# A change to a kernel

A Trainium2 kernel in raw Bass. Each change is traced through the code before it is run; then its result is given, and at the end why.

## The inputs

The reference program's inputs, by name, type and shape:

~~~text
L0_attn_x: float32 [8, 512, 128]
L0_attn_Wq: float32 [128, 128]
L0_attn_bq: float32 [128]
L0_attn_Wk: float32 [128, 8]
L0_attn_bk: float32 [8]
L0_attn_Wv: float32 [128, 8]
L0_attn_bv: float32 [8]
L0_attn_Wo: float32 [128, 128]
L0_attn_bo: float32 [128]
L0_ffn_Wqkv: float32 [6, 128, 3072]
L0_ffn_q_scale: float32 [6, 64]
L0_ffn_k_scale: float32 [6, 64]
L0_ffn_Wo: float32 [6, 1024, 128]
L0_ffn_ln_g: float32 [6, 128]
L0_ffn_ln_b: float32 [6, 128]
L0_ffn_W1: float32 [6, 128, 682]
L0_ffn_b1: float32 [6, 682]
L0_ffn_W2: float32 [6, 341, 128]
L0_ffn_b2: float32 [6, 128]
~~~

## The kernel

This version passes the check below. Parts that the changes do not touch are left out, as marked.

~~~python
from contextlib import ExitStack
import numpy as np
import concourse.bass as bass
from concourse.bass import OrderedEngineSet
from concourse import mybir
from concourse.alu_op_type import AluOpType as ALU
ACT = mybir.ActivationFunctionType
AX = mybir.AxisListType
F32 = mybir.dt.float32
F32R = mybir.dt.float32r
BF16 = mybir.dt.bfloat16
I32 = mybir.dt.int32
P = 128
B, S, D = 8, 512, 128
TILES = S // P
MQA_H, MQA_D = 16, 8
DEPTH, H, DH = 6, 16, 64
INNER = H * DH
WINDOW = 32
FF = int(D * 4 * 2 / 3)
FC = -(-FF // P)
FR = FF - (FC - 1) * P
BIAS_ROW = 96
# ... lines 24 to 27 left out
L2_EPS2 = 1e-24
# ... lines 29 to 33 left out
def rotary_tables():
# ... lines 35 to 39 left out
    power = ((t - S // 2) / np.float32(WINDOW // 2)).astype(np.float32)
    scale = np.power(base[None, :].astype(np.float64), power[:, None].astype(np.float64))
    cos, sin = np.cos(freqs.astype(np.float64)), np.sin(freqs.astype(np.float64))
    both = lambda a, b: np.concatenate([a, b], -1)
# ... lines 44 to 49 left out
PER_GROUP = MQA_H // GROUPS
# ... lines 51 to 79 left out
def piece_of(i):
    kind, layer, k = SPLITS[i]
    slot, turn = i % len(PIECES), i // len(PIECES)
    n = INNER // 2 if kind == "qkv" else FF
    return kind, layer, k, slot, turn, slice(slot * (INNER // 2), slot * (INNER // 2) + n)
def mqa_stage(nc, c, semaphore, weights, x_in, credits, ready, kept, of_layer, tables_in, residual):
    with ExitStack() as ctx:
# ... lines 87 to 108 left out
        kT = [sb(f"a_kT{p}", [P, PER_GROUP, S], F32R) for p in range(2)]
# ... lines 110 to 126 left out
        no_rows, bias_done, zeroed, selected, padded, v_ones = sem("no_rows"), sem("bias"), sem("zeroed"), sem("selected"), sem("padded"), sem("v_ones")
# ... lines 128 to 144 left out
        def _(sp):
# ... lines 146 to 164 left out
            for n in range(1, P // WINDOW):
                rows = slice(n * WINDOW, (n + 1) * WINDOW)
                for mask in ("mask_win", "mask_first"):
                    sp.dma_start(c[mask][rows, :], c["mask_win"][0:WINDOW, :]).then_inc(spread, 16)
            for k in range(4):
                sp.dma_start(tables[:, k, :, :], tables_in[k].rearrange("(t p) d -> p t d", p=P)).then_inc(tables_loaded, 16)
            def load_split(i):
# ... lines 172 to 175 left out
                else:
                    in_ = of_layer["W1"][layer, :, k * FF:(k + 1) * FF]
# ... lines 178 to 211 left out
            sp.wait_ge(spread, 16 * 2 * (P // WINDOW - 1))
            sp.wait_ge(stored, 16 * B)
        @block.gpsimd
        def _(pool):
# ... lines 216 to 225 left out
            nc.gpsimd.memset(ka[:, :, :, 25:26].bitcast(F32), -1.0).then_inc(padded, 1)
# ... lines 227 to 265 left out
            def spread_keys(b, i):
                pool.wait_ge(k_flat_done, b + 1)
                at_least(pool, st_full, 3 * MQA_H * (b - 1))
                nc.gpsimd.tensor_scalar(kT[b % 2][:, i, :], k_flat[:, :], own_rows[:, i:i + 1], None,
# ... lines 270 to 296 left out
            for n, b, h in steps():
# ... lines 298 to 311 left out
                elif n == -AHEAD:
                    for mask in ("mask_win", "mask_first"):
                        own = c[mask][0:WINDOW, :].rearrange("p (h k) -> p h k", k=2 * WINDOW)
                        if mask == "mask_win":
                            pool.wait_ge(zeroed, 2)
                        select(own, [[0, 8], [1, 2 * WINDOW]], ALU.is_ge, 0, MASKED, -1)
                        pool.wait_ge(selected, step[0])
                        select(own, [[0, 8], [-1, 2 * WINDOW]], ALU.is_ge, WINDOW, MASKED, 1)
                        pool.wait_ge(selected, step[0])
                    select(own, [[0, 8], [1, 2 * WINDOW]], ALU.is_ge, -WINDOW, MASKED, 0)
# ... lines 322 to 351 left out
        def _(pe):
# ... lines 353 to 361 left out
            def scores(m, qt, fill):
                b, g, i = m // MQA_H, m % MQA_H // PER_GROUP, m % PER_GROUP
                out, keys = score[fill % 2], kT[b % 2]
# ... lines 365 to 377 left out
            def scoresT(n, k):
# ... lines 379 to 383 left out
                for kt in PROB_BANKS[k]:
                    width = S - kt * P
                    last = nc.tensor.matmul(scoreT[k][:, at:at + width], kT[b % 2][:, i, kt * P:(kt + 1) * P],
# ... lines 387 to 590 left out
        def _(dve):
# ... lines 592 to 605 left out
            def other_constants():
# ... lines 607 to 610 left out
                nc.vector.memset(c["mask_win"][0:WINDOW, :], 0.0)
                nc.vector.memset(c["mask_first"][0:WINDOW, :], 0.0).then_inc(zeroed, 1)
# ... lines 613 to 704 left out
            for n, b, h in steps():
                if n == FIRST_STEP:
# ... lines 707 to 709 left out
                    dve.wait_ge(padded, 1)
# ... lines 711 to 745 left out
QKV = 3 * INNER
PAIRS = H // 2
HALF = PAIRS // 2
KEYS = 2 * WINDOW
WINDOWS = P // WINDOW
PART = {"q": 0, "k": 1, "v": 2}
HALVES = S // (2 * P)
PER = TILES // HALVES
HS = PER * P
STEPS = B * HALVES
LEAD = 2
G_COL, B_COL = 2 * FC, 2 * FC + 1
# ... lines 758 to 773 left out
NEXT_WEIGHTS = {
# ... lines 775 to 778 left out
    "SP": {(-2, "VM:1"): "Tq", (-1, "VM:0"): "Tk", (2, "VM:0"): "FC F2"},
# ... lines 780 to 796 left out
RELEASE = {"Tq": ("q_T", 1), "Tk": ("k_T", 1), "X": ("pT", 1), "V": ("oT", 1), "W": ("x_mid", 1),
           "mean": ("centred", 1), "var": ("xn", 1), "GG": ("gelu", FC), "AA": ("gated", FC),
# ... lines 799 to 805 left out
    found, at = {}, 0
# ... lines 807 to 814 left out
    return next(at for _, n, at in tokens("PE") if n == name and (at - t) % PER == 0)
def steps_of(engine, at=None, begin=0, end=None):
    steps = []
    if at == -LEAD:
        steps += [((piece,), None, "", 0) for piece in ("FC", "F2") if engine == "SP"]
    if at == -LEAD and engine == "SP":
        steps.append((("LO",), None, "", 0))
    for token, name, t in tokens(engine):
        tile = None if at is None else (PER * at + t if name not in FFN else PER * (at - LAG))
        if end is None and at is not None and at >= STEPS - HALVES:
            pieces = NEXT_WEIGHTS.get(engine, {}).get((at - STEPS, token), "").split()
            steps += [((piece,), None, "", 1) for piece in pieces]
        if tile is not None and (tile < begin or (end is not None and tile >= end)):
            continue
        if engine == "Act" and name == "EO" and tile is not None and tile % (PER * STEPS) == 0:
            steps.append((("NO",), 0, "", tile // (PER * STEPS)))
        steps.append(((name,), t, token, 0 if tile is None else tile // (PER * STEPS)))
        if tile is None:
            continue
        if (engine, name) == ("SP", "VM") and tile == PER * STEPS + 1 and end is None:
            steps.append((("LO",), t - 2, "", 1))
        if at % STEPS == LAG and end is None and (engine, name) in (("Act", "FSQ"), ("DVE", "FV")):
# ... lines 837 to 839 left out
    at = STEPS - 1
# ... lines 841 to 845 left out
        same = [(t, x) for x, kind, t in tokens(engine) if kind == name and (name in FFN or (int(n) - t) % PER == 0)]
        t, steady = same[0]
        at = int(n) + LAG if name in FFN else (int(n) - t) // PER
        yield at, (name,), t, steady
def layer_events(sem):
# ... lines 851 to 853 left out
    return {
        **each("xs_in", "xs_hi", "xs", "floor", "guess", "norm"), "newton": Events(sem("newton"), 7 * PER, LEAD + 1),
        **each(*(f"{w}_{n}" for w in "qk" for n in ("sums", "added", "ready", "T_full", "T"))),
# ... lines 857 to 861 left out
        "gelu": Events(sem("gelu"), FC, LEAD + 1), "gated": Events(sem("gated"), FC, LEAD + 1),
# ... lines 863 to 866 left out
def layers_stage(nc, c, e, w, prepared, kept, residual, out_dram):
    with ExitStack() as ctx:
# ... lines 869 to 875 left out
        in_lo, in_w1, in_w1_lo = sb("in_lo", [P, QKV]), sb("in_w1", [P, 2, FC * P]), sb("in_w1_lo", [P, 2, FC * P])
        wo = sb("wo", [P, INNER // P, D])
        w1_hi, w1_lo = sb("w1_hi", [P, 2, FC * P], F32R), sb("w1_lo", [P, 2, FC * P], F32R)
        col, w2 = sb("ffn_col", [P, 2 * FC + 2]), sb("w2", [P, FC, D])
        xb = sb("xbb", [P, HS])
        gain, shift = col[:, G_COL:G_COL + 1], col[:, B_COL:B_COL + 1]
        xs, xs_hi, xs_lo = sb("xsb", [P, HS]), sb("xs_hib", [P, HS], F32R), sb("xs_lob", [P, HS], F32R)
        squares = sb("squares", [P, INNER])
        sums, floors, norms = sb("sumsb", [P, 2, 2, H, 2]), sb("floors", [P, 2, 2 * H]), sb("norms", [P, 2, 2 * H])
# ... lines 885 to 887 left out
        kT = sb("kTb", [P, PAIRS, HS])
# ... lines 889 to 894 left out
        weights, attnT = sb("weightsb", [P, PAIRS, 2, KEYS]), sb("attnT", [P, PAIRS, HS])
        xf, xc, fsq = sb("xfb", [P, HS + 1]), sb("xcb", [P, HS]), sb("fsqb", [P, HS])
        xn_hi, xn_lo = sb("xn_hib", [P, HS], F32R), sb("xn_lob", [P, HS], F32R)
        f_var, f_rstd = sb("f_varb", [P, PER]), sb("f_rstdb", [P, PER])
        hidden = sb("hidden", [P, FC, HS])
        proj, score = banks("proj"), banks("score")
        ring = [banks("ring0"), banks("ring1")]
        padded, ready, sp_ready = sem("padded"), sem("pe_ready"), sem("sp_ready")
# ... lines 903 to 906 left out
        p_turns = {w_: sem(f"p_turns_{w_}") for w_ in "qk"}
        written = sem("s_written")
        stat6, stat = sb("o_stat6", [P, 2, TILES, 6]), sb("o_stat", [P, 2, TILES, 2])
        o_var, o_rstd = sb("o_var", [P, 2, TILES]), sb("o_rstd", [P, 2, TILES])
        turned, stats, var_done, rstd_done = sem("o_turned"), sem("o_stats"), sem("o_vard"), sem("o_rstdd")
        normalised, summed, stored, x_loaded = sem("o_normalised"), sem("o_summed"), sem("o_stored"), sem("o_x_loaded")
        AT_ONCE = QKV // S
        block = ctx.enter_context(nc.Block())
        ident, ident_bf, ones = c["ident"], c["ident_bf"], c["ones"]
        xT = c["xT"]
        def wait_tile(eng, name, t, when, k=1):
            base, p = when
            eng.wait_ge(e[name].sem, e[name].at((t + PER * p) * (e[name].per // PER) + k, base))
        def wait_halves(eng, name, t, when):
            wait_tile(eng, name, t, when, 2)
        def heads_half(kind):
            half = "ab".index(kind[0])
            return half, slice(half * INNER // 2, (half + 1) * INNER // 2)
        def wait_half(eng, name, when, k=1):
            base, p = when
            eng.wait_ge(e[name].sem, e[name].at((p - LAG) * e[name].per + k, base))
        def wait_pair(eng, name, t, when, k=1):
            base, p = when
            eng.wait_ge(e[name].sem, e[name].at((p + t // PER) * e[name].per + k, base))
        def residual_of(u):
            b, first, n = UNITS[u]
            if b < AT_ONCE:
                return in_qkv[:, b * S + first * P:b * S + (first + n) * P]
            at = (b - AT_ONCE) * S + first * P
            return in_lo[:, at:at + n * P]
        def turned_of(u):
            return proj[:, u % 2 * 512:u % 2 * 512 + UNITS[u][2] * P]
        def normal_of(u):
            return squares[:, u % 2 * S:u % 2 * S + UNITS[u][2] * P]
        def wait_moved(eng, t, when):
            base, p = when
            moved = e[f"v_moved{t % PER}"]
            eng.wait_ge(moved.sem, moved.at((p + t // PER) * 160 + 160, base))
        def where(b, p, t):
            off, tile = divmod(PER * p + t, TILES)
            return (off % B if b is None else b + off), tile
# ... lines 948 to 953 stand in the diff
                for s_, t, token, ahead in steps_of(name, *place):
                    step(s_, t, token, when, b, layer + ahead if ahead else layer)
            def middle(layer):
                with eng.Fori(LAG, B - 1) as b:
                    base = eng.snap(layer * STEPS + b * HALVES)
                    for p in range(HALVES):
                        cycle((base, p), b, layer)
            for at in range(-LEAD, HALVES * LAG):
                cycle((0, at), None, 0, at)
            one = OrderedEngineSet([eng.engine])
            registers = nc.alloc_registers(f"{name}_layer", engines=one)
            nc.regs_mov(registers, 0)
            nc.br(f"{name}_layer_loop", engines=one)
            with nc.body(f"{name}_layer_loop", valid_engines=one):
                layer = nc.snap(registers, min_val=0, max_val=DEPTH - 2)
                new_layer(layer)
                middle(layer)
                base = eng.snap(layer * STEPS)
                for at in range(STEPS - HALVES, STEPS + HALVES * LAG):
                    if at == STEPS - HALVES:
                        back = nc.engines[eng.engine].mark_branch_hint_location()
                    cycle((base, at), None, layer, at)
                nc.regs_alu(registers, registers, 1, op=mybir.AluOpType.add)
                nc.engines[eng.engine].br_lt(registers, DEPTH - 1, on_true=f"{name}_layer_loop",
                                             on_false=f"{name}_layer_end").branch_hint(back)
            nc.switch_bb(f"{name}_layer_end")
            last_layer()
            middle(DEPTH - 1)
            base = (DEPTH - 1) * STEPS
            for at in range(STEPS - HALVES, STEPS - 1):
                cycle((base, at), None, DEPTH - 1, at, 0, PER * STEPS)
            for at, s_, t, token in last_steps(name):
                step(s_, t, token, (base, at), None, DEPTH - 1)
        def columns_of(x):
            at = PART[x[0]] * INNER + int(x[1]) * (INNER // 2)
            return slice(at, at + INNER // 2)
        def high_done(new):
            return new * 2 + 1
        def low_done(new):
            return new * 2 + 2
        def of_heads(x):
            return x.rearrange("p (h a d) -> p h a d", a=2, d=DH // 2)
        @block.sync
        def _(sp):
            def step(s_, t, token, when, b, new):
                kind = s_[0]
                if kind == "VM":
# ... lines 1001 to 1008 left out
                    for a in range(2):
                        rows = a * KEYS
                        out, in_ = v_win[:, t % 2, :, :, :], v[:, tile, a, :, :]
                        sp.dma_start(out[rows:rows + WINDOW, 0], v[P - WINDOW:P, before, a, :, :]).then_inc(moved, 16)
                        sp.dma_start(out[rows + WINDOW:rows + KEYS, 0], in_[0:WINDOW]).then_inc(moved, 16)
                        for n in range(1, WINDOWS):
                            sp.dma_start(out[rows:rows + KEYS, n], in_[(n - 1) * WINDOW:(n + 1) * WINDOW])\
                                .then_inc(moved, 16)
                elif kind == "LO":
                    if t is not None:
# ... lines 1019 to 1024 left out
                elif kind in ("Tq", "Tk"):
                    w_, j = kind[1], "qk".index(kind[1])
                    wait_halves(sp, f"{w_}_rotated", PER * STEPS - 1 - PER * when[1], when)
                    sp.sem_inc(sp_ready, 1)
                    n = 2 * TILES * DH
                    sp.dma_start(turns[:, 2 * j:2 * j + 2, :, :].rearrange("p k t d -> p (k t d)"),
                                 kept["turns"][bass.ds(new, 1), :, j * n:(j + 1) * n].rearrange("l p n -> (l p) n"))\
                        .then_inc(p_turns[w_], 16)
                else:
                    ffn_weights(kind, t, when, new)
            def ffn_weights(kind, t, when, new):
# ... lines 1036 to 1038 left out
                if kind == "F2":
# ... lines 1040 to 1042 left out
                    sp.dma_start(w2[:, 0:FC - 1, :], w["W2"][one, 0:(FC - 1) * P, :].rearrange("a (c p) n -> p (a c) n", p=P))\
                        .then_inc(p_ffn, 16)
                    sp.dma_start(w2[0:FR, FC - 1, :], w["W2"][one, (FC - 1) * P:FF, :].rearrange("a p n -> (a p) n")).then_inc(p_ffn, 16)
                    sp.dma_start(w2[BIAS_ROW:BIAS_ROW + 1, FC - 1, :], w["b2"][one]).then_inc(p_ffn, 16)
                elif kind == "FC":
# ... lines 1048 to 1050 left out
                    for k in range(2):
                        for j in range(FC):
                            n, first = P if j < FC - 1 else FR, k * FF + j * P
                            sp.dma_start(col[0:n, k * FC + j:k * FC + j + 1],
                                         flat(w["b1"][one, first:first + n]).rearrange("(n a) -> n a", a=1)).then_inc(p_ffn, 16)
                    for at, x in ((G_COL, "ln_g"), (B_COL, "ln_b")):
                        sp.dma_start(col[:, at:at + 1], flat(w[x][one]).rearrange("(n a) -> n a", a=1)).then_inc(p_ffn, 16)
            def load_first_ffn_weights(layer):
                one = bass.ds(layer, 1)
                for k in range(2):
                    sp.dma_start(in_w1[:, k, 0:FF], w["W1"][one, :, k * FF:(k + 1) * FF].rearrange("a k n -> (a k) n"))\
                        .then_inc(w1_loaded, 16)
                sp.dma_start(in_w1_lo[:, :, 0:FF], kept["w1"][one, :, :, :].rearrange("l p k n -> (l p) k n")).then_inc(w1_loaded, 16)
            def new_layer(layer):
                one = bass.ds(layer + 1, 1)
                for x in PIECES:
                    sp.wait_ge(p_qkv[x], low_done(layer))
                sp.sem_inc(sp_ready, 1)
                for k in range(2):
                    half = slice(k * QKV // 2, (k + 1) * QKV // 2)
                    sp.dma_start(in_qkv[:, half], w["Wqkv"][one, :, half].rearrange("a k n -> (a k) n")).then_inc(qkv_loaded, 16)
                    sp.dma_start(in_lo[:, half], kept["qkv"][one, :, half].rearrange("a k n -> (a k) n")).then_inc(qkv_loaded, 16)
                sp.wait_ge(p_w1_hi, layer + 1)
                sp.sem_inc(sp_ready, 1)
                sp.wait_ge(p_w1_lo, layer + 1)
                sp.sem_inc(sp_ready, 1)
                load_first_ffn_weights(layer + 1)
            def last_layer():
                for x in PIECES:
                    sp.wait_ge(p_qkv[x], low_done(DEPTH - 1))
                sp.sem_inc(sp_ready, 1)
                sp.dma_start(in_qkv[:, :].rearrange("p (n d) -> p n d", d=D), residual[:, 0:AT_ONCE * TILES, :])\
                    .then_inc(x_loaded, 16)
                sp.dma_start(in_lo[:, 0:(B - AT_ONCE) * S].rearrange("p (n d) -> p n d", d=D),
                             residual[:, AT_ONCE * TILES:B * TILES, :]).then_inc(x_loaded, 16)
            for x in PIECES:
                sp.sem_inc(p_qkv[x], 2)
            for w_ in "qk":
                sp.sem_inc(p_turns[w_], 16)
            sp.wait_ge(padded, 3)
            load_first_ffn_weights(0)
            run(sp, "SP", step, new_layer, last_layer)
            for u, (b, first, n) in enumerate(UNITS):
                sp.wait_ge(summed, u + 1)
                sp.dma_start(out_dram[b].rearrange("(t p) d -> p t d", p=P)[:, first:first + n, :],
                             residual_of(u).rearrange("p (t d) -> p t d", d=D)).then_inc(stored, 16)
            sp.wait_ge(stored, 16 * len(UNITS))
            sp.wait_ge(qkv_loaded, (DEPTH - 1) * 64)
            sp.wait_ge(w1_loaded, DEPTH * 48)
            sp.wait_ge(p_ffn, DEPTH * 176)
# ... lines 1101 to 1117 stand in the diff
                for n, limit in enumerate((c["three"], c["twelve"])):
                    if n:
                        wait_tile(pool, "newton", t, when, 4)
                    nc.gpsimd.tensor_tensor(z, y, y, ALU.mult).then_inc(e["newton"].sem, 1)
                    wait_tile(pool, "newton", t, when, 4 * n + 1)
                    nc.gpsimd.tensor_tensor(z, z, x, ALU.mult).then_inc(e["newton"].sem, 1)
                    wait_tile(pool, "newton", t, when, 4 * n + 2)
                    nc.gpsimd.tensor_tensor(z, limit[:, :], z, ALU.subtract).then_inc(e["newton"].sem, 1)
                    wait_tile(pool, "newton", t, when, 4 * n + 3)
                    nc.gpsimd.tensor_tensor(y, y, z, ALU.mult).then_inc(e["newton" if n == 0 else "norm"].sem, 1)
            def step(s_, t, token, when, b, new):
                kind = s_[0]
                w_, j, p = kind[-1], "qk".find(kind[-1]), when[1]
                if kind == "N":
                    inverse_roots(t, when)
                elif kind in ("Aq", "Ak"):
                    wait_halves(pool, f"{w_}_rotated", t, when)
                    both = by_cos[:, t % 2, j, :]
                    nc.gpsimd.tensor_tensor(both, both, by_sin[:, j, :], ALU.add).then_inc(e[f"{w_}_added"].sem, 1)
                elif kind in ("Mq", "Mk"):
                    wait_tile(pool, f"{w_}_added", t, when)
                    wait_tile(pool, "norm", t, when)
                    heads = by_cos[:, t % 2, j, :].rearrange("p (h d) -> p h d", d=DH)
                    inverse = norms[:, t % 2, j * H:(j + 1) * H].unsqueeze(2).broadcast_to([P, H, DH])
                    nc.gpsimd.tensor_tensor(heads, heads, inverse, ALU.mult).then_inc(e[f"{w_}_ready"].sem, 1)
                elif kind == "PN":
                    wait_tile(pool, "pT_full", t - 1, when)
                    wait_tile(pool, "recip", t, when)
                    heads = lambda x: x[:, :, :, :].rearrange("p i a k -> p (i a) k")
                    nc.gpsimd.tensor_tensor(heads(weights), heads(probs), recip[:, t % 2, :].unsqueeze(2)
                                            .broadcast_to([P, H, KEYS]), ALU.mult).then_inc(e["weights"].sem, 1)
                elif kind == "XSd":
                    if b is None and (PER * p + t) % (PER * STEPS) == 0:
                        for half in "01":
                            pool.wait_ge(p_qkv["q" + half], low_done(new))
                    wait_tile(pool, "xs_hi", t, when)
# ... lines 1154 to 1159 stand in the diff
                        pool.wait_ge(p_w1_lo, new + 1)
                    wait_half(pool, "xn", when)
                    pool.sem_inc(pool_ready, 1)
                    nc.gpsimd.tensor_scalar(xb[:, :], xc[:, :], gain, shift, ALU.mult, ALU.add).then_inc(e["xb"].sem, 1)
                elif kind == "Xl":
                    wait_half(pool, "xb", when)
                    wait_half(pool, "xn_hi", when)
                    nc.gpsimd.tensor_tensor(xn_lo[:, :], xb[:, :], xn_hi[:, :].bitcast(F32), ALU.subtract)\
                        .then_inc(e["xn_lo"].sem, 1)
                elif kind == "YR":
                    n = UNITS[t][2]
                    pool.wait_ge(var_done, t + 1)
                    nc.gpsimd.tensor_tensor(o_rstd[:, t % 2, 0:n], o_var[:, t % 2, 0:n], c["minus_half"][:, 0:n],
                                            ALU.pow).then_inc(rstd_done, 1)
                elif kind == "YA":
                    pool.wait_ge(x_loaded, 32)
                    pool.wait_ge(normalised, t + 1)
                    nc.gpsimd.tensor_tensor(residual_of(t), residual_of(t), normal_of(t), ALU.add).then_inc(summed, 1)
                elif kind == "FP":
# ... lines 1179 to 1189 stand in the diff
                if name in FFN:
                    return event, k - LAG * e[event].per
                if e[event].per == 1:
                    return event, t // PER + k
                return event, t * (e[event].per // PER) + k
            def take(token, name, t, when):
                slot = SLOT[token]
                if slot in user:
                    event, k = user[slot]
                    pe.wait_ge(e[event].sem, e[event].at(k, when[0]))
                user[slot] = release(name, t)
                return ring[slot]
            def next_cycle(cycles=1):
                for slot, (event, k) in user.items():
                    user[slot] = (event, k - cycles * e[event].per)
            def step(s_, t, token, when):
                kind = s_[0]
                w_ = kind[-1]
                if kind[1:] in ("Pq", "Pk", "Pv"):
                    part = PART[w_]
                    half, _ = heads_half(kind)
                    if w_ != "q":
                        wait_tile(pe, f"{'qk'[part - 1]}_rotated", t, when, 1 + half)
                    elif half == 0:
                        wait_tile(pe, "xs", t, when)
                        wait_tile(pe, "v", t - 1, when)
                    tile = slice((t % PER) * P, (t % PER + 1) * P)
                    cols = slice(part * INNER + half * 512, part * INNER + half * 512 + 512)
                    out = proj[:, half * 512:half * 512 + 512]
                    nc.tensor.matmul(out, xs_hi[:, tile], qkv_hi[:, cols], start=True, stop=False)
                    nc.tensor.matmul(out, xs_hi[:, tile], qkv_lo[:, cols], start=False, stop=False)
                    nc.tensor.matmul(out, xs_lo[:, tile], qkv_hi[:, cols], start=False, stop=True)\
                        .then_inc(e[f"{w_}_proj"].sem, 1)
                elif kind in ("Tq", "Tk"):
                    j = "qk".index(w_)
                    out = take(token, kind, t, when)
                    wait_tile(pe, f"{w_}_ready", t, when)
                    for i in range(PAIRS):
                        last = nc.tensor.transpose(out[:, i * P:(i + 1) * P], by_cos[:, t % 2, j, i * P:(i + 1) * P],
                                                   ident[:, :])
                    last.then_inc(e[f"{w_}_T_full"].sem, 1)
                elif kind == "S":
# ... lines 1232 to 1236 left out
                    for i in range(PAIRS):
                        for n in range(WINDOWS):
                            queries = slice(n * WINDOW, (n + 1) * WINDOW)
                            for a in range(2):
                                rows = slice(a * DH, (a + 1) * DH)
                                at = a * 512 + i * KEYS
                                first = (t % PER) * P + (n - 1) * WINDOW
                                keys = kT[rows, i, first:first + KEYS]
                                if first < 0:
                                    keys = kT[rows, i, :].rearrange("p (g k) -> p g k", k=WINDOW)[:, ::-(HS // WINDOW - 1), :]
# ... lines 1247 to 1256 left out
                elif kind == "V":
# ... lines 1258 to 1261 left out
                    for chunk in range(HALF):
                        for n in range(WINDOWS):
                            queries = slice(n * WINDOW, (n + 1) * WINDOW)
                            for c_ in range(2):
                                for a in range(2):
                                    i, rows = c_ * HALF + chunk, slice(a * KEYS, (a + 1) * KEYS)
                                    at = a * 512 + chunk * P + n * WINDOW
                                    last = nc.tensor.matmul(out[c_ * DH:(c_ + 1) * DH, at:at + WINDOW],
# ... lines 1270 to 1272 left out
                elif kind == "W":
                    out = take(token, kind, t, when)
                    wait_tile(pe, "oT", t, when)
                    for i in range(PAIRS):
                        a, chunk = i // HALF, i % HALF
                        last = nc.tensor.matmul(out[:, 0:HS], wo[:, 2 * chunk + a, :], attnT[:, i, :], start=(i == 0),
# ... lines 1279 to 1294 left out
            def ffn(kind, token, t, when):
                if kind == "mean":
                    out = take(token, kind, t, when)
                    wait_half(pe, "xf", when)
                    nc.tensor.matmul(out[:, 0:HS], c["mean_of"][:, :], xf[:, 0:HS], start=True,
                                     stop=True).then_inc(e["mean_full"].sem, 1)
                elif kind == "var":
                    out = take(token, kind, t, when)
                    wait_half(pe, "f_square", when)
                    for i in range(PER):
                        last = nc.tensor.matmul(out[:, i:i + 1], fsq[:, i * P:(i + 1) * P], c["mean_of"][:, 0:1],
                                                start=True, stop=True)
                    last.then_inc(e["var_full"].sem, 1)
                elif kind == "spread":
                    wait_half(pe, "f_rstd", when)
                    out = ring[SLOT["var"]][:, 512:512 + HS]
                    for i in range(PER):
                        last = nc.tensor.transpose(out[:, i * P:(i + 1) * P], f_rstd[:, i:i + 1].broadcast_to([P, P]),
                                                   ident[:, :])
                    last.then_inc(e["spread_full"].sem, 1)
                elif kind in ("GG", "AA"):
                    part, full = (1, "gate_full") if kind == "GG" else (0, "up_full")
                    out = take(token, kind, t, when)
                    wait_half(pe, "xn_lo", when)
                    for k in range(FC):
                        cols, at = slice(k * P, (k + 1) * P), slice(k * HS, (k + 1) * HS)
                        nc.tensor.matmul(out[:, at], w1_hi[:, part, cols], xn_hi[:, :], start=True, stop=False)
                        nc.tensor.matmul(out[:, at], w1_hi[:, part, cols], xn_lo[:, :], start=False, stop=False)
                        last = nc.tensor.matmul(out[:, at], w1_lo[:, part, cols], xn_hi[:, :], start=False, stop=True)
                    last.then_inc(e[full].sem, 1)
                elif kind == "F4":
                    out = take(token, kind, t, when)
                    wait_half(pe, "gated", when, FC)
                    for j in range(FC):
                        n = P if j < FC - 1 else BIAS_ROW + 1
                        last = nc.tensor.matmul(out[:, 0:HS], w2[0:n, j, :], hidden[0:n, j, :], start=(j == 0),
                                                stop=(j == FC - 1))
                    last.then_inc(e["y_full"].sem, 1)
            def cycle(base, *place):
                for s_, t, token, _ in steps_of("PE", *place):
                    step(s_, t, token, (base, 0))
                next_cycle()
            for a in range(2):
                last = nc.tensor.matmul(score[:, a * 512:a * 512 + 512], ident_bf[:, :], c["mask_win"][:, :],
# ... lines 1339 to 1344 stand in the diff
            for token, name, t in tokens("PE"):
                if name in RINGS:
                    user[SLOT[token]] = release(name, t)
            next_cycle()
            one = OrderedEngineSet([pe.engine])
            with nc.Fori(LAG, DEPTH * STEPS - 1, engines=one, hint_back_edge=True) as n:
                cycle(n)
            now = STEPS - 1
            for at, s_, t, token in last_steps("PE"):
                next_cycle(at - now)
                now = at
# ... lines 1356 to 1362 stand in the diff
                kind = s_[0]
                w_, p = kind[-1], when[1]
                if kind == "XSa":
                    wait_halves(act, "v_proj", t - 2, when)
                    slot = slice((t % PER) * P, (t % PER + 1) * P)
                    wait_tile(act, "xs", t - 2, when)
                    copy(xs[low, slot], columns(b, p, t, low, 0, P))
                    copy(xs[high, slot], columns(b, p, t, high, -1, P - 1)).then_inc(e["xs_in"].sem, 1)
                    wait_tile(act, "xs_in", t, when)
                    copy(xs_hi[:, slot], xs[:, slot]).then_inc(e["xs_hi"].sem, 1)
                elif kind[1:] in ("Qq", "Qk"):
                    half, cols = heads_half(kind)
                    if half == 0 and w_ == "q":
                        wait_tile(act, "k_sums", t - 1, when)
                    elif half == 0:
                        wait_tile(act, "q_sums", t, when)
# ... lines 1379 to 1384 stand in the diff
                         proj[:, :].rearrange("p (i a d) -> p i a d", a=2, d=DH)).then_inc(e["v"].sem, 1)
                elif kind == "IG":
                    for x in "qk":
                        wait_tile(act, f"{x}_ready", t - 2, when)
                    wait_tile(act, "floor", t, when)
                    nc.scalar.activation(norms[:, t % 2, :], floors[:, t % 2, :].bitcast(I32), ACT.Exp, scale=GUESS_SCALE,
                                         bias=c["guess_bias"][:, 0:1]).then_inc(e["guess"].sem, 1)
                elif kind == "EQ":
                    wait_tile(act, "s_full", t - 2, when)
                    wait_tile(act, "q_T_full", t, when)
                    copy(qT[:, t % 2, :, :], ring[SLOT[f"Tq:{in_cycle('Tq', t)}"]][:, :].rearrange("p (i n) -> p i n", n=P))\
                        .then_inc(e["q_T"].sem, 1)
                elif kind == "EK":
                    wait_tile(act, "s_full", t - 1, when)
                    wait_tile(act, "k_T_full", t, when)
                    copy(kT[:, :, (t % PER) * P:(t % PER + 1) * P],
                         ring[SLOT[f"Tk:{in_cycle('Tk', t)}"]][:, :].rearrange("p (i n) -> p i n", n=P))\
                        .then_inc(e["k_T"].sem, 1)
                elif kind == "MK":
                    mask = c["mask_first" if where(b, p, t)[1] == 0 else "mask_win"]
                    wait_tile(act, "shifted", t - 1, when)
                    copy(score[:, :].rearrange("p (a k) -> p a k", a=2),
                         mask[:, :].unsqueeze(1).broadcast_to([P, 2, 512])).then_inc(e["masked"].sem, 1)
                elif kind == "EXP":
                    wait_tile(act, "shifted", t, when)
                    nc.scalar.activation(probs[:, :, :, :], probs[:, :, :, :], ACT.Exp).then_inc(e["exp"].sem, 1)
                elif kind == "EX":
                    wait_tile(act, "pv_full", t - 1, when)
                    wait_tile(act, "pT_full", t, when)
                    copy(pT[:, :, :], ring[SLOT[f"X:{in_cycle('X', t)}"]][:, :].rearrange("p (i n) -> p i n", n=P))\
                        .then_inc(e["pT"].sem, 1)
                elif kind == "EO":
                    if t % PER == 0:
                        wait_pair(act, "w_full", t - 1, when)
                    wait_tile(act, "pv_full", t, when)
                    copy(attnT[:, :, (t % PER) * P:(t % PER + 1) * P], ring[SLOT[f"V:{in_cycle('V', t)}"]][:, :].rearrange("p (i n) -> p i n", n=P))\
                        .then_inc(e["oT"].sem, 1)
                elif kind == "NO":
                    act.wait_ge(wo_loaded, new * 32 + 32)
                elif kind[:3] == "hi_":
                    x = kind[3:]
                    act.wait_ge(qkv_loaded, new * 64)
                    wait_tile(act, f"{x[0]}_proj", PER * STEPS - 1 - PER * p, when, 1 + int(x[1]))
                    cols = columns_of(x)
                    copy(qkv_hi[:, cols], in_qkv[:, cols]).then_inc(p_qkv[x], 1)
                elif kind == "NF":
                    act.wait_ge(w1_loaded, new * 48 + 48)
                    wait_half(act, "up_full", when, 0)
                    copy(w1_hi[:, :, :], in_w1[:, :, :]).then_inc(p_w1_hi, 1)
                elif kind == "XF":
                    wait_half(act, "centred", when, 0)
                    wait_half(act, "x_mid", when)
                    copy(xf[low, 0:HS], columns(b, p, -PER * LAG, low, 0, HS))
                    if where(b, p, -PER * LAG)[1] == 0:
                        copy(xf[high, 0:HS + 1], columns(b, p, -PER * LAG, high, -1, HS)).then_inc(e["xf"].sem, 1)
                    else:
                        copy(xf[high, 0:1], xf[high, HS:HS + 1])
                        copy(xf[high, 1:HS], columns(b, p, -PER * LAG, high, 0, HS - 1)).then_inc(e["xf"].sem, 1)
                elif kind == "FSQ":
                    wait_half(act, "centred", when)
                    nc.scalar.activation(fsq[:, :], xc[:, :], ACT.Square).then_inc(e["f_square"].sem, 1)
                elif kind == "XH":
                    if b is None and p % STEPS == LAG:
                        act.wait_ge(p_ffn, new * 176 + 176)
                    wait_half(act, "xn", when)
                    nc.scalar.activation(xn_hi[:, :], xc[:, :], ACT.Identity, scale=gain, bias=shift)\
                        .then_inc(e["xn_hi"].sem, 1)
                elif kind == "GEL":
                    wait_half(act, "gate_full", when)
                    for k in range(FC):
                        n = P if k < FC - 1 else FR
# ... lines 1456 to 1466 stand in the diff
                if kind[1:] in ("Cq", "Ck"):
                    half, cols = heads_half(kind)
                    tile = where(b, p, t)[1]
                    if half == 0 and b is None and (PER * p + t) % (PER * STEPS) == 0:
                        dve.wait_ge(p_turns[w_], new * 16 + 16)
                        for x in "01":
                            dve.wait_ge(p_qkv[("k" if w_ == "q" else "v") + x], low_done(new))
                    if half == 0:
                        wait_tile(dve, f"{w_}_T_full", t - 2, when)
                        wait_tile(dve, f"{w_}_added", t - 1, when)
                    wait_tile(dve, f"{w_}_square", t, when, 1 + half)
                    heads = of_heads(proj[:, cols])
                    def table(n):
                        return turns[:, 2 * j + n, tile, :].rearrange("p (a d) -> p a d", a=2).unsqueeze(1)\
                            .broadcast_to([P, H // 2, 2, DH // 2])
                    nc.vector.tensor_tensor(of_heads(by_cos[:, t % 2, j, cols]), heads, table(0), ALU.mult)
# ... lines 1483 to 1488 stand in the diff
                                            ALU.add).then_inc(e[f"{w_}_sums"].sem, 1)
                    if w_ == "k":
                        wait_tile(dve, "q_sums", t, when)
                        wait_tile(dve, "k_sums", t, when)
                        nc.vector.tensor_reduce(floors[:, t % 2, :], sums[:, t % 2, :, :, :].rearrange("p j h a -> p (j h) a"),
                                                AX.X, ALU.max).then_inc(e["floor"].sem, 1)
                elif kind == "MX":
                    wait_tile(dve, "s_full", t, when)
                    nc.vector.tensor_reduce(row_max[:, :, :].rearrange("p a i -> p (a i)"),
                                            score[:, :].rearrange("p (g k) -> p g k", k=KEYS), AX.X,
                                            ALU.max).then_inc(e["row_max"].sem, 1)
                elif kind == "SB":
                    wait_tile(dve, "weights", t - 1, when)
                    wait_tile(dve, "row_max", t, when)
                    nc.vector.tensor_tensor(probs[:, :, :, :].rearrange("p i a k -> p a i k"),
                                            score[:, :].rearrange("p (a i k) -> p a i k", a=2, k=KEYS),
                                            row_max[:, :, :].unsqueeze(3).broadcast_to([P, 2, PAIRS, KEYS]),
                                            ALU.subtract).then_inc(e["shifted"].sem, 1)
                elif kind == "RS":
                    wait_tile(dve, "exp", t, when)
                    nc.vector.tensor_reduce(denom[:, t % 2, :], probs[:, :, :, :].rearrange("p i a k -> p (i a) k"),
                                            AX.X, ALU.add).then_inc(e["denom"].sem, 1)
                    wait_tile(dve, "denom", t, when)
                    nc.vector.reciprocal(recip[:, t % 2, :], denom[:, t % 2, :]).then_inc(e["recip"].sem, 1)
                elif kind == "WX":
                    wait_pair(dve, "w_full", t, when)
                    x = columns(b, p, t + 1 - PER, every, 0, HS)
                    nc.vector.tensor_tensor(x, ring[SLOT[f"W:{in_cycle('W', t)}"]][:, 0:HS], x, ALU.add)\
                        .then_inc(e["x_mid"].sem, 1)
                elif kind[:3] == "lo_":
                    x = kind[3:]
                    cols = columns_of(x)
                    dve.wait_ge(p_qkv[x], high_done(new))
                    nc.vector.tensor_copy(qkv_lo[:, cols], in_lo[:, cols]).then_inc(p_qkv[x], 1)
                elif kind == "NF":
                    dve.wait_ge(p_w1_hi, new + 1)
                    nc.vector.tensor_copy(w1_lo[:, :, :], in_w1_lo[:, :, :]).then_inc(p_w1_lo, 1)
                elif kind == "YS":
                    n = UNITS[t][2]
                    dve.wait_ge(turned, t + 1)
                    for i in range(n):
# ... lines 1530 to 1549 left out
            def ffn(kind, b, when):
                ring_of = lambda name: ring[SLOT[name]]
                if kind == "XC":
                    wait_half(dve, "mean_full", when)
                    nc.vector.tensor_tensor(xc[:, :], xf[:, 0:HS], ring_of("mean")[:, 0:HS], ALU.subtract)\
# ... lines 1555 to 1559 left out
                elif kind == "XM":
                    wait_half(dve, "spread_full", when)
                    nc.vector.tensor_tensor(xc[:, :], xc[:, :], ring_of("var")[:, 512:512 + HS], ALU.mult)\
                        .then_inc(e["xn"].sem, 1)
                elif kind == "AM":
                    for k in range(FC):
                        n = P if k < FC - 1 else FR
# ... lines 1567 to 1569 left out
                        nc.vector.scalar_tensor_tensor(out=hidden[0:n, k, :], in0=ring_of("AA")[0:n, k * HS:(k + 1) * HS],
                                                       scalar=col[0:n, k:k + 1], in1=hidden[0:n, k, :], op0=ALU.add,
                                                       op1=ALU.mult).then_inc(e["gated"].sem, 1)
                elif kind == "XN":
                    wait_half(dve, "y_full", when)
                    x = columns(b, when[1], -PER * LAG, every, 0, HS)
                    nc.vector.tensor_tensor(x, ring_of("F4")[:, 0:HS], x, ALU.add).then_inc(e["x_new"].sem, 1)
            run(dve, "DVE", step)
def program(nc, a, out_dram):
    with ExitStack() as ctx:
# ... lines 1580 to 1595 left out
        kept = {"qkv": dram("qkv_low", DEPTH, P, QKV), "w1": dram("w1_low", DEPTH, P, FF_PARTS, FF),
# ... lines 1597 to 1615 left out
~~~

## The check

Each version is built for the chip and then run in the instruction-level simulator with its race detector on. The run must end, and the outputs must be finite and agree with the reference within bounds. A version can fail by a data race, a semaphore race, a deadlock, NaN or inf, wrong values, a read of memory that it has not written, or a refusal by the build. The simulator fills memory that was never written with NaN and refuses most reads of bytes that still belong to an earlier tile.

## Change 1, to the kernel above

~~~diff
--- before.py
+++ after.py
@@ -948,6 +948,8 @@
         def columns(b, p, t, rows, begin, end):
             seq, tile = where(b, p, t)
             return xT[rows, bass.ds(seq, 1), 1 + tile * P + begin:1 + tile * P + end].rearrange("p a n -> p (a n)")
+        def first_tile(b, p, t):
+            return b is None and PER * p + t == 0
         low, high, every = slice(0, P // 2), slice(P // 2, P), slice(0, P)
         def run(eng, name, step, new_layer=lambda layer: None, last_layer=lambda: None):
             def cycle(when, b, layer, *place):
@@ -1101,17 +1103,19 @@
             sp.wait_ge(wo_loaded, DEPTH * 32)
         @block.gpsimd
         def _(pool):
-            nc.gpsimd.memset(kT[:, :, HS - WINDOW:HS], 0.0)
-            nc.gpsimd.memset(sums[:, :, :, :, 1], L2_EPS2)
-            nc.gpsimd.memset(w2[:, FC - 1, :], 0.0)
-            for x in (in_w1, in_w1_lo):
-                nc.gpsimd.memset(x[:, :, FF:FC * P], 0.0)
-            nc.gpsimd.memset(col[:, :], 0.0)
-            nc.gpsimd.memset(hidden[:, FC - 1, :], 0.0).then_inc(padded, 1)
-            pool.wait_ge(padded, 1)
-            nc.gpsimd.memset(hidden[BIAS_ROW:BIAS_ROW + 1, FC - 1, :], 1.0).then_inc(padded, 1)
-            pool.wait_ge(padded, 2)
-            nc.gpsimd.memset(v[P - WINDOW:P, TILES - 1, :, :, :], 0.0).then_inc(padded, 1)
+            def clear():
+                nc.gpsimd.memset(kT[:, :, HS - WINDOW:HS], 0.0)
+                nc.gpsimd.memset(sums[:, :, :, :, 1], L2_EPS2)
+                nc.gpsimd.memset(w2[:, FC - 1, :], 0.0)
+                for x in (in_w1, in_w1_lo):
+                    nc.gpsimd.memset(x[:, :, FF:FC * P], 0.0)
+                nc.gpsimd.memset(col[:, :], 0.0)
+                nc.gpsimd.memset(hidden[:, FC - 1, :], 0.0).then_inc(padded, 1)
+                pool.wait_ge(padded, 1)
+                nc.gpsimd.memset(hidden[BIAS_ROW:BIAS_ROW + 1, FC - 1, :], 1.0).then_inc(padded, 1)
+                pool.wait_ge(padded, 2)
+                nc.gpsimd.memset(v[P - WINDOW:P, TILES - 1, :, :, :], 0.0).then_inc(padded, 1)
+                pool.wait_ge(padded, 3)
             def inverse_roots(t, when):
                 x, y, z = floors[:, t % 2, :], norms[:, t % 2, :], newton[:, :]
                 wait_tile(pool, "guess", t, when)
@@ -1154,6 +1158,8 @@
                     slot = slice((t % PER) * P, (t % PER + 1) * P)
                     nc.gpsimd.tensor_tensor(xs_lo[:, slot], xs[:, slot], xs_hi[:, slot].bitcast(F32),
                                             ALU.subtract).then_inc(e["xs"].sem, 1)
+                    if first_tile(b, p, t):
+                        clear()
                 elif kind == "XL":
                     if b is None and p % STEPS == LAG:
                         pool.wait_ge(p_ffn, new * 176 + 176)
@@ -1179,11 +1185,9 @@
                     wait_half(pool, "f_var", when)
                     nc.gpsimd.tensor_tensor(f_rstd[:, :], f_var[:, :], c["minus_half"][:, 0:PER],
                                             ALU.pow).then_inc(e["f_rstd"].sem, 1)
-            pool.wait_ge(padded, 3)
             run(pool, "Pool", step)
         @block.tensor
         def _(pe):
-            pe.wait_ge(padded, 3)
             user = {}
             def release(name, t):
                 event, k = RELEASE[name]
@@ -1339,6 +1343,8 @@
                                         start=True, stop=True)
             last.then_inc(written, 1)
             for at in range(-LEAD, LAG):
+                if at == 0:
+                    pe.wait_ge(padded, 3)
                 cycle(at, at)
             for event, k in user.values():
                 pe.wait_ge(e[event].sem, e[event].at(k, LAG))
@@ -1356,7 +1362,6 @@
                 step(s_, t, token, ((DEPTH - 1) * STEPS + at, 0))
         @block.scalar
         def _(act):
-            act.wait_ge(padded, 3)
             def copy(out, in_):
                 return nc.scalar.activation(out, in_, ACT.Copy)
             def step(s_, t, token, when, b, new):
@@ -1379,6 +1384,9 @@
                     wait_tile(act, f"{w_}_proj", t, when, 1 + half)
                     nc.scalar.activation(squares[:, cols], proj[:, cols], ACT.Square).then_inc(e[f"{w_}_square"].sem, 1)
                 elif kind == "EV":
+                    if first_tile(b, p, t):
+                        act.wait_ge(padded, 3)
+                        act.wait_ge(written, 1)
                     wait_moved(act, t + 1 - TILES, when)
                     wait_halves(act, "v_proj", t, when)
                     copy(v[:, where(b, p, t)[1], :, :, 0:DH].rearrange("p a i d -> p i a d"),
@@ -1456,11 +1464,9 @@
                         nc.scalar.activation(hidden[0:n, k, :], ring[SLOT["GG"]][0:n, k * HS:(k + 1) * HS], ACT.Gelu,
                                              bias=col[0:n, FC + k:FC + k + 1]).then_inc(e["gelu"].sem, 1)
                     nc.scalar.activation(exp_table[:, :], c["minus_half"][:, 0:1], ACT.Exp)
-            act.wait_ge(written, 1)
             run(act, "Act", step)
         @block.vector
         def _(dve):
-            dve.wait_ge(padded, 3)
             def step(s_, t, token, when, b, new):
                 kind = s_[0]
                 w_, j, p = kind[-1], "qk".find(kind[-1]), when[1]
@@ -1483,6 +1489,8 @@
                     swapped = of_heads(by_sin[:, j, cols])[:, :, ::-1, :]
                     nc.vector.tensor_tensor(swapped, heads, table(1), ALU.mult).then_inc(e[f"{w_}_rotated"].sem, 1)
                 elif kind in ("Rq", "Rk"):
+                    if first_tile(b, p, t) and w_ == "q":
+                        dve.wait_ge(padded, 3)
                     wait_tile(dve, "norm", t - 2, when)
                     wait_halves(dve, f"{w_}_square", t, when)
                     nc.vector.tensor_reduce(sums[:, t % 2, j, :, 0], squares[:, :].rearrange("p (h d) -> p h d", d=DH), AX.X,
~~~

### Trace

1. Diff inventory, in order.
- `first_tile(b, p, t)`: new helper, true when `b is None and PER * p + t == 0`.
- Pool prologue: eight memset lines move into `clear()`. They touch `kT[:, :, HS-WINDOW:HS]`, `sums[..., 1]`, `w2[:, FC-1, :]`, pad columns of `in_w1`/`in_w1_lo`, `col`, `hidden[:, FC-1, :]` and its bias row, and `v[P-WINDOW:P, TILES-1]`. Semaphore `padded` goes 1, 2, 3; a closing `pool.wait_ge(padded, 3)` is included.
- Pool `XSd`: calls `clear()` after the `xs` increment of the first tile.
- Pool: the wait before `run` goes away.
- PE: the `padded` wait moves from the top to the cycle `at == 0`.
- Act: the `padded` and `written` waits move to the first-tile `EV`.
- DVE: the `padded` wait moves to the first-tile `Rq`.

2. Constants. S = 512 gives TILES = 4 and HALVES = 2, so PER = 2, HS = 256, STEPS = 16. LEAD is 2.

3. How often does `clear()` run? In the prologue, `cycle((0, at), None, 0, at)` starts at at = -2, and `steps_of` drops any tile = 2*at + t below 0. `XSd` meets tile 0 once there. In `middle`, b is a register value, so `b is None` is false and the register is never compared. In the layer loop at runs from 14, so 2*at + t is about 28 or more; the new layer's first tile is 32, not 0. `last_steps` yields at near 15 and up. One run only, so `padded` ends at 3 and no clear lands on live data of a later layer.

4. Does Pool reach `clear()` without help from an engine that waits on it? Before it, `XSd` waits `p_qkv["q0"]` and `["q1"]` for `low_done(0)` = 2. SP executes `sp.sem_inc(p_qkv[x], 2)` ahead of its own `sp.wait_ge(padded, 3)`. Next is `wait_tile(pool, "xs_hi", t, when)`, which Act's `XSa` raises for tile 0. `XSa` waits only on `v_proj` and `xs` two tiles back, which is nothing at tile 0, then on its own `xs_in`. Act no longer waits on `padded` ahead of that, so the cycle that a leftover top-of-Act wait would form does not exist.

5. Could Act reach `EV` of tile 0 first and block? `EV` waits `v_proj`, whose matmuls follow `wait_tile(pe, "xs", ...)`, itself fed by `XSa` and `XSd` of tile 0. So `XSa` of tile 0 precedes `EV` in any order that could work at all. Pool then runs `clear()` with waits only on `padded` itself. `Rq` on DVE and `at == 0` on PE likewise wait on three increments that need none of their later work. No ring of waits.

6. SP blocks on `padded` before `load_first_ffn_weights(0)`, `FC`, `F2` and `LO`. Can Pool or Act need one of those loads before the clear? The printed waits ahead of it are those of step 4: none on `w1_loaded`, `p_ffn` or `wo_loaded`. The `w2`, `col` and `in_w1` transfers still come after the zeros. Closed by `sp.wait_ge(padded, 3)`.

7. `sums`. The `L2_EPS2` column is read by the `floors` reduction in `Rk`, after `wait_tile(dve, "q_sums", t, when)`. `Rq` of tile 0 precedes it on the DVE queue and now waits `padded` 3. Earlier DVE work is `Cq`, which touches `proj`, `turns`, `by_cos` and `by_sin`; none is cleared. The gate on `w_ == "q"` is enough because `Rk` itself needs `q_sums`.

8. `kT`. The memset covers columns 224 to 255. `S` for tile 0 has first = -32 and reads that window. Could `S` of tile 0 fall in cycle -1, ahead of PE's wait at cycle 0? The token table is left out. The data chain decides: `S` needs tile 0's keys through `EK`, which waits `k_T_full`; `Tk` waits `k_ready`; `Mk` waits `norm`; `norm` comes from `guess`, which waits `floor`; `floor` follows the DVE wait on `padded` 3. The printed part of `S` omits its wait lines, but the key data it consumes travels this chain. `EK` of tile 1 overwrites columns 128 to 255 and waits `s_full` of tile 0, hence also after the clear.

9. `v`. The memset covers rows 96 to 127 of tile 3. `EV` of tile 0 writes tile 0 after `padded` 3, and `EV` of tile 3 follows on the same Act queue. `VM` of tile 0 reads `v[P - WINDOW:P, before, ...]` on SP, behind SP's wait. Ordered on both sides.

10. `hidden`, `col`, `in_w1`. `GEL`, `AM`, `NF`, `XH` and `XL` belong to FFN work at cycles from LAG on, since tile = 2*(at - LAG) must be nonnegative. Act and DVE have by then passed `EV` and `Rq` of tile 0. Pool passed its own closing wait, and PE passed `at == 0`. `F4` reads the bias row after `gated`.

11. `written`. The PE prologue matmul fills `score`, marking its bits so the masks written by `MK` get accumulated on. Could `MK` for tile 0 precede `EV` for tile 0 on Act and race? The order is in the left-out tokens. `MK` serves `S`, a later pipeline stage than the projection; earlier Act steps `Qq` and `Qk` of tile 0 wait `q_proj`/`k_proj`, PE matmuls issued after the `score` fill, and the Trainium skill states for TensorE that matmuls start and complete in program order. `MK` would have to come before even those to be exposed, ahead of all projection work. No printed line puts it there; the residue is an unseen order, not a fault.

12. Other Act work before the wait: `XSa` touches `xs`, `xs_hi` and `xT`; `Qq` and `Qk` touch `squares` and `proj`. None is cleared, and `proj` and `score` are separate bank allocations. `IG` waits `floor`, behind DVE's `padded` wait.

13. Pool neighbours. `clear()` follows the `xs_lo` subtraction, which shares no bytes with the memsets. The bias row overlaps the `hidden` memset and keeps its `pool.wait_ge(padded, 1)`. The next Pool step comes after `padded` 3. Operands are SBUF memsets as before, legal on GpSimd, and no space is added.

14. Weighing. No wait cycle, no unordered pair and no second clear turned up. The riskiest new access is `S` of tile 0 reading the zeroed `kT` window, closed by `dve.wait_ge(padded, 3)` in `Rq` through `floor`, `norm`, `k_ready` and `k_T`. The remaining doubt is the unprinted Act order of `MK` and `EV`. The forecast is that the version passes.

Verdict before the run: it passes the check (chance of passing: 88 in 100).

### Result

The version passed the check. It also gave the right result on a Trainium2 chip.

## Why change 1 passed

A near version failed with a data race:

~~~text
RaceCondition: Serialization hazard (Pool instruction with Q7 core 0 writing SBUF partitions 96-111 then Pool instruction with Q7 core 6 writing SBUF partitions 96-111): the earlier instruction is Pool instruction #537 and engine Pool is only synchronized with Pool instructions through #536 when the current instruction issues; two Q7 cores both reading, or both writing, the same 16 SBUF partitions at the same time can corrupt data and hang the Pool engine (seen on trn2 hardware). Make the Pool engine wait for the earlier instruction's completion before it issues the current one.
Earlier instruction:
[cut]
~~~

From that version to this one:

~~~diff
--- before.py
+++ after.py
@@ -1116,4 +1116,5 @@
                 pool.wait_ge(padded, 2)
                 nc.gpsimd.memset(v[P - WINDOW:P, TILES - 1, :, :, :], 0.0).then_inc(padded, 1)
+                pool.wait_ge(padded, 3)
             def inverse_roots(t, when):
                 x, y, z = floors[:, t % 2, :], norms[:, t % 2, :], newton[:, :]
~~~

The place most easily broken is the end of `clear()` on the Pool queue. Its last memset is `nc.gpsimd.memset(v[P - WINDOW:P, TILES - 1, :, :, :], 0.0)`, an operand that starts at partition 96. Q7 cores are counted from the operand's start, so core 0 writes partitions 96-111. In an instruction that starts at partition 0, those partitions belong to core 6. Pool program order does not hold core 6 back: the Trainium skill's GPSIMD engine reference says consecutive Pool instructions are not a barrier between Q7 cores.

The near version lacked only `pool.wait_ge(padded, 3)` after that memset. Its message names this pair of cores on partitions 96-111, the earlier one unsynchronized. The earlier instruction is the `v` memset: the added line waits for its increment, and the bias-row memset, the only other printed Pool operand that starts at 96, is already waited for by `pool.wait_ge(padded, 2)`. The later is a Pool step whose name the cut message does not give.

In the kernel before the change, `pool.wait_ge(padded, 3)` ahead of `run(pool, "Pool", step)` gave this protection. The change removes that line and restores the wait inside `clear()`. The two inner waits, for `padded` 1 and 2, separate the bias-row memset, which also starts at 96, from its neighbours. The deciding rule is the message's: wait for the earlier Pool instruction before another core writes the same 16 partitions.

The trace in hindsight. The forecast was right; The trace's reasons cover the readers on the other engines, but not the hazard that the near run exposed. Step 13 came closest: "The next Pool step comes after `padded` 3" is the closing fact, yet the step gives no reason of core mapping and justifies the bias-row wait by overlapping bytes alone. Step 14 ranked `S` reading `kT` as riskiest instead. Step 11 rested on the left-out Act order of `MK` and `EV`, and step 8 partly on left-out wait lines of `S`. The pass settles both for the schedule built, and the chip run gave the right result.

To carry over. When Pool instructions move with their waits, compare the start partition of each with its Pool neighbours': if two starts put different Q7 cores on the same 16 partitions, both reading or both writing, a completion wait or an explicit drain must stand between them, even where no bytes overlap.
